# Decoder layer with linear self-attention, masked cross-attention and routed experts

A Trainium2 kernel in raw Bass, and a series of changes to it. Each change is traced through the code, then its result is given.

The kernel carries eight batches through three stages: A is self-attention with random exponential features, B is masked cross-attention, and C routes tokens to the top experts out of eight. One iteration runs A for batch i, B for batch i − 1 and C for batch i − 2, and each of the tensor, scalar, vector and Pool engines walks the same step list and takes the steps it owns. The sync engine issues all loads, the tensor engine fills PSUM banks, the scalar and vector engines evacuate them, and the Pool engine helps to transform the results in SBUF. `Count` semaphores start two batches ahead, so that `at` waits for a producer and `back` waits for an earlier reader; `Landing` does the same for DMAs. Constant regions are set once by memsets counted on `presets` and `vector_presets`, and the expert weights are split into high and low parts during the first two iterations.

## The inputs

The reference program's inputs, by name, type and shape:

~~~text
x: float32 [8, 112, 256]
ctx_1024: float32 [8, 375, 256]
mask_Bx1x1xS2_ik0: int32 [8, 1, 1, 375]
L0_attn_Wq: float32 [256, 256]
L0_attn_bq: float32 [256]
L0_attn_Wk: float32 [256, 256]
L0_attn_bk: float32 [256]
L0_attn_Wv: float32 [256, 256]
L0_attn_bv: float32 [256]
L0_attn_Wo: float32 [256, 256]
L0_attn_bo: float32 [256]
L0_attn_orf: float32 [64, 16]
L0_xattn_fc_w: float32 [256, 256]
L0_xattn_fc_b: float32 [256]
L0_ffn_router_w: float32 [8, 256]
L0_ffn_up_proj: float32 [8, 256, 512]
L0_ffn_down_proj: float32 [8, 256, 256]
~~~

## The kernel

This version passes the check below. Parts that the changes do not touch are left out, as marked.

~~~python
from contextlib import ExitStack
import concourse.bass as bass
from concourse import mybir
F32 = mybir.dt.float32
F16 = mybir.dt.float16
I32 = mybir.dt.int32
U32 = mybir.dt.uint32
ACT = mybir.ActivationFunctionType
ALU = mybir.AluOpType
AX_X = mybir.AxisListType.X
B, T, D = 8, 112, 256
S2, CH = 375, 125
NC = S2 // CH
H, DH, M = 16, 16, 64
KT = D // 128
E, DE = 8, 256
PAIRS = H // 2
QUADS = H // 4
V1 = DH + 1
FEATURE_EPS = 1e-6
LN_EPS = 1e-5
SHIFT = 64.0
BIG = 60000.0
WSCALE = 64.0
EXPERTS = (["up_a0", "up_b0", "up_a1", "up_b1"]
           + [f"{s}{e - 2 * (s == 'down')}" for e in range(2, E) for s in ("up_a", "up_b", "down")]
           + ["gap", f"down{E - 2}", f"down{E - 1}", "finish", "store"])
MAIN = """
    B.max0 A.qk B.max1 C B.max2 C.route1 A.v B.max3 C A.k_features B.max4 C C.route2 B.max5 C A.q_features B.max6 C
    A.high0 B.max7 C B.shift C C A.kv B.unit0 B.unit1 C A.read B.unit2 B.unit3 C A.low0 A.normalize B.unit4 A.high1 B.unit5 C
    A.low1 A.turn B.unit6 B.unit7 C A.low2 B.unit8 A.output B.unit9 C A.low3 B.unit10 B.unit11 C A.apply B.gather C
    B.normalize C B.turn C A.pack B.output C C B.apply C C C B.turn_x C C B.logits C C C
"""
def order():
    experts = iter(EXPERTS)
    steps = [("C", next(experts)) if s == "C" else tuple(s.split(".")) for s in MAIN.split()]
    assert next(experts, None) is None
    return steps
ORDER = order()
LAG = {"A": 0, "B": 1, "C": 2}
class Count:
    def __init__(self, nc, ctx, name, per=1):
        self.sem = ctx.enter_context(nc.semaphore(name))
        self.per = per
        nc.sync.sem_inc(self.sem, 2 * self.per)
    def at(self, b, k=None):
        return b * self.per + (2 * self.per + (self.per if k is None else k))
    def back(self, b, depth=1):
        return b * self.per + (3 - depth) * self.per
class Landing:
    def __init__(self, nc, ctx, name, n=1):
        self.rise = 16 * n
        self.sem = [ctx.enter_context(nc.semaphore(f"{name}{p}")) for p in range(2)]
        for s in self.sem:
            nc.sync.sem_inc(s, self.rise)
    def at(self, b, p):
        return (b - p) * (self.rise // 2) + 2 * self.rise
    def back(self, b, p):
        return (b - p) * (self.rise // 2) + self.rise
def build(nc, x_rows, x_cols, ctx_cols, ctx_rows, mask, w_q, w_k, w_v, w_o, w_fc, b_qk, b_v, b_o, b_fc,
          orf_rows, w_router, w_experts, ident, picks, out):
    with ExitStack() as ctx:
        def sb(name, shape, dt=F32):
            return ctx.enter_context(nc.sbuf_tensor(name, shape, dt))
        def bank(name):
            return ctx.enter_context(nc.psum_tensor(name, [128, 512], F32))
        def sem(name):
            return ctx.enter_context(nc.semaphore(name))
# ... lines 69 to 74 left out
        EW = KT * 2 * DE + DE // 128 * D
        NX = 3
# ... lines 77 to 113 left out
        NP = 4
# ... lines 115 to 139 left out
        NH = 4
# ... lines 141 to 160 left out
        def count(name, per=1):
            return Count(nc, ctx, name, per)
# ... lines 163 to 188 left out
        x2t_mm, x2h_ready, x2l_ready, lg_mm, lg_ready = count("x2t_mm"), count("x2h_ready"), count("x2l_ready"), count("lg_mm"), count("lg_ready")
        route = count("route", 8)
        ee_ready, gate_ready = count("ee_ready"), count("gate_ready")
        hd_high, hd_low = count("hd_high", E), count("hd_low", E)
        up_mm, th_ready, w1_ready, hd_ready = (count(n, E) for n in ("up_mm", "th_ready", "w1_ready", "hd_ready"))
        dn_mm, acc_ready = count("dn_mm", E), count("acc_ready", E)
        stc_ready, mvc_ready, rsc_ready = count("stc_ready"), count("mvc_ready"), count("rsc_ready", 2)
        y_ready = count("y_ready")
        waited = sem("waited")
        def hold(eng, sem_, value):
            eng.wait_ge(sem_, value)
            eng.sem_inc(waited, 1)
        PRESETS = 13
        block = ctx.enter_context(nc.Block())
        def iteration(steps, i, half, stages):
            for stage, step in ORDER:
                if step in EXPERTS and "W" in stages:
                    n = EXPERTS.index(step)
                    if ("W", "split") in steps and n % 6 == 1 and n // 6 < E // 2:
                        steps["W", "split"](i * (E // 2) + n // 6)
                elif stage in stages and (stage, step) in steps:
                    steps[stage, step](i - LAG[stage], (half - LAG[stage]) % 2)
        def pipeline(eng, steps):
            iteration(steps, 0, 0, "AW")
            iteration(steps, 1, 1, "ABW")
            with eng.Fori(2, B - 1, 2) as i:
                iteration(steps, i, 0, "ABC")
                iteration(steps, i + 1, 1, "ABC")
            iteration(steps, B, B % 2, "BC")
            iteration(steps, B + 1, (B + 1) % 2, "C")
        @block.sync
        def _(sp):
            def load_x(b, p):
                sp.wait_ge(xbo_ready.sem, xbo_ready.back(b, 2))
                sp.wait_ge(v_mm.sem, v_mm.back(b, 2))
                sp.dma_start(xc[:, p], x_cols[bass.ds(b, 1)].rearrange("o p k t -> (o p) k t")).then_inc(x_in.sem[p], 16)
                sp.dma_start(xr[0:T, p, :], x_rows[bass.ds(b, 1)].rearrange("o t d -> (o t) d")).then_inc(x_in.sem[p], 16)
            def load_context(b, p):
                sp.wait_ge(kp_low.sem, kp_low.back(b, 2))
                for r in range(3):
                    sp.dma_start(kc[32 * r:32 * r + 32, p], ctx_cols[bass.ds(b, 1)].rearrange("o r g s -> (o r) g s")).then_inc(ctx_in.sem[p], 16)
                sp.wait_ge(pv_mm.sem, pv_mm.back(b, 2))
                sp.dma_start(vx[:, p], ctx_rows[bass.ds(b, 1)].rearrange("o s c h v -> (o s) c h v")).then_inc(v_in.sem[p], 16)
                sp.wait_ge(s_mm.sem, s_mm.back(b, 2))
                sp.dma_start(kp[97:98, p], mask_h[0:1, bass.ds(b * S2, S2)].rearrange("o (u s) -> o u s", u=1).to_broadcast([1, PAIRS, S2])).then_inc(mrow_in.sem[p], 16)
            for dst, src, done in (
                    (wqk[:, 0], w_q, qk_weights_in), (wqk[:, 1], w_k, qk_weights_in), (bqk[:], b_qk, qk_weights_in),
                    (orf[:], orf_rows, qk_weights_in), (wv[:], w_v, v_weights_in), (bv[:], b_v, v_weights_in),
                    (idn[:], ident, consts_in), (pick[:], picks, consts_in), (mask_i[:], mask, mask_in)):
                if src is w_v:
                    sp.wait_ge(presets, 1)
                    load_x(0, 0)
                sp.dma_start(dst, src).then_inc(done, 16)
            sp.wait_ge(mask_ready, 1)
            sp.wait_ge(presets, PRESETS)
            load_context(0, 0)
            for dst, src in ((bo[0:T], b_o), (wo[:], w_o), (wr[:], w_router), (wfc[:], w_fc), (bfc[0:T], b_fc)):
                sp.dma_start(dst, src).then_inc(tail_weights_in, 16)
            for e in range(2):
                sp.dma_start(wex[:, e % NX], w_experts[:, e]).then_inc(experts_in[e], 16)
            load_x(1, 1)
            load_context(1, 1)
            for e in range(2, E):
                if e >= NX:
                    sp.wait_ge(low_weights, 1 + e - NX + 1)
                sp.dma_start(wex[:, e % NX], w_experts[:, e]).then_inc(experts_in[e], 16)
            with sp.Fori(2, B - 1, 2) as b:
                load_x(b, 0)
                load_context(b, 0)
                load_x(b + 1, 1)
                load_context(b + 1, 1)
            for b in (B - 2, B - 1):
                sp.wait_ge(y_out.sem[b % 2], y_out.at(b, b % 2))
        @block.tensor
        def _(pe):
            def a_qk(b, p):
                if isinstance(b, int) and b == 0:
                    pe.wait_ge(qk_weights_in, 4 * 16)
                pe.wait_ge(x_in.sem[p], x_in.at(b, p))
                pe.wait_ge(ra_ready.sem, ra_ready.back(b))
                for n in range(2):
# ... lines 270 to 275 left out
            def a_v(b, p):
                if isinstance(b, int) and b == 0:
                    pe.wait_ge(v_weights_in, 2 * 16)
                pe.wait_ge(qp_ready.sem, qp_ready.back(b))
                for k in range(KT):
                    mm = nc.tensor.matmul(pa[1][0:T, 0:D], xc[:, p, k], wv[:, k], start=(k == 0), stop=(k == KT - 1))
                mm.then_inc(v_mm.sem, 1)
            def a_k_features(b, p):
                pe.wait_ge(squares.sem, squares.at(b))
                for i in range(2):
                    if i == 1:
                        pe.wait_ge(v_ready.sem, v_ready.at(b))
                    for t in (2 * i, 2 * i + 1):
                        mm = nc.tensor.matmul(pa[i][0:T, (t % 2) * 256:(t % 2) * 256 + 256], qk[:, 1, t], orf[:],
                                              start=True, stop=True)
                    mm.then_inc(kf_mm.sem, 1)
            def a_q_features(b, p):
                for u in range(2):
                    pe.wait_ge(kf_exp.sem, kf_exp.at(b, u + 1))
                    mm = nc.tensor.matmul(pa[u][:, 0:4 * T], orf[:, u * 128:u * 128 + 128],
                                          qk[:, 0].rearrange("p t n -> p (t n)"), start=True, stop=True)
                    mm.then_inc(qf_mm.sem, 1)
            def a_kv(b, p):
                pe.wait_ge(kf_ready.sem, kf_ready.at(b))
                pe.wait_ge(qf_exp.sem, qf_exp.at(b, 1))
                for h in range(H):
                    r, c = 64 * (h % 2), h * V1
                    mm = nc.tensor.matmul(pa[0][r:r + 64, c:c + V1], kf[0:T, h * M:(h + 1) * M], v1[:, h],
                                          start=True, stop=True)
                mm.then_inc(kv_mm.sem, 1)
            def a_read(b, p):
                pe.wait_ge(bd_ready.sem, bd_ready.at(b))
                pe.wait_ge(qf_ready.sem, qf_ready.at(b))
                for j in range(PAIRS):
                    r, c = 64 * (j % 2), j // 2
                    mm = nc.tensor.matmul(pa[1][r:r + 64, c * T:(c + 1) * T], bd[:, j], qf[:, j % 2, j // 2],
                                          start=True, stop=True)
                mm.then_inc(ao_mm.sem, 1)
            def a_normalize(b, p):
                if isinstance(b, int) and b == 0:
                    pe.wait_ge(consts_in, 2 * 16)
                pe.wait_ge(ao_ready.sem, ao_ready.at(b))
                for c in range(4):
                    mm = nc.tensor.transpose(pa[0][0:T, c * 128:c * 128 + 128], ao[:, c], idn[:])
                mm.then_inc(aot_mm.sem, 1)
            def a_turn(b, p):
                pe.wait_ge(an_ready.sem, an_ready.at(b))
                for k in range(KT):
                    mm = nc.tensor.transpose(pa[1][:, k * T:(k + 1) * T], an[:, k * 128:k * 128 + 128], idn[0:T, 0:T])
                mm.then_inc(ant_mm.sem, 1)
            def a_output(b, p):
                if isinstance(b, int) and b == 0:
                    pe.wait_ge(tail_weights_in, 5 * 16)
                pe.wait_ge(ant_ready.sem, ant_ready.at(b))
                for k in range(KT):
                    mm = nc.tensor.matmul(pa[0][0:T, 0:D], ant[:, k], wo[:, k], start=(k == 0), stop=(k == KT - 1))
                mm.then_inc(wo_mm.sem, 1)
            def a_pack(b, p):
                pe.wait_ge(qs_ready.sem, qs_ready.at(b))
                if isinstance(b, int) and b == 0:
                    pe.wait_ge(ident_ready, 1)
                dst = pa[1][:, 0:PAIRS * T // 2].bitcast(F16)
                for g in range(PAIRS):
                    mm = nc.tensor.transpose(dst[:, g * T:(g + 1) * T], qs[:, g], idh[0:T, 0:T])
                mm.then_inc(qp_mm.sem, 1)
            def b_max(n):
                def step(b, p):
                    if n == 0:
                        pe.wait_ge(qp_ready.sem, qp_ready.at(b))
# ... lines 345 to 355 left out
            def b_shift(b, p):
                pe.wait_ge(nm_ready.sem, nm_ready.at(b))
                for n in range(2):
                    dst = psc[n][:, 0:8 * T // 2].bitcast(F16)
                    for h in range(8):
                        mm = nc.tensor.transpose(dst[96:97, h * T:(h + 1) * T], nm[:, 8 * n + h:8 * n + h + 1],
                                                 idh[0:T, 0:T], tile_position=(0, 96))
                    mm.then_inc(nmt_mm.sem, 1)
# ... lines 364 to 373 left out
            def b_unit(u):
                def step(b, p):
                    q, c = u // NC, u % NC
                    if u < 2:
# ... lines 378 to 388 left out
            def b_gather(b, p):
                values(b, p, QUADS * NC - 1)
            def b_normalize(b, p):
                pe.wait_ge(bo2_ready.sem, bo2_ready.at(b))
                for c in range(4):
                    mm = nc.tensor.transpose(psc[0][0:T, c * 128:c * 128 + 128], bo2[:, c], idn[:])
                mm.then_inc(bot_mm.sem, 1)
            def b_turn(b, p):
                pe.wait_ge(bn_ready.sem, bn_ready.at(b))
                for k in range(KT):
                    mm = nc.tensor.transpose(psc[1][:, k * T:(k + 1) * T], bn[:, k * 128:k * 128 + 128], idn[0:T, 0:T])
                mm.then_inc(bnt_mm.sem, 1)
            def b_output(b, p):
                pe.wait_ge(bnt_ready.sem, bnt_ready.at(b))
                for k in range(KT):
                    mm = nc.tensor.matmul(psc[0][0:T, 0:D], bnt[:, k], wfc[:, k], start=(k == 0), stop=(k == KT - 1))
                mm.then_inc(fc_mm.sem, 1)
            def b_turn_x(b, p):
                pe.wait_ge(x2_ready.sem, x2_ready.at(b))
                for k in range(KT):
                    mm = nc.tensor.transpose(psc[1][:, k * T:(k + 1) * T], x2[:, p, k * 128:k * 128 + 128], idn[0:T, 0:T])
                mm.then_inc(x2t_mm.sem, 1)
            def b_logits(b, p):
# ... lines 412 to 420 left out
                mm.then_inc(lg_mm.sem, 1)
            def c_up(e, half):
                def step(b, p):
                    if half == 0:
                        if e == 0:
# ... lines 426 to 431 left out
                    for m in (2 * half, 2 * half + 1):
                        n = 0
                        for ws, xs in ((wex_l, x2h), (wex_h, x2l), (wex_h, x2h)):
                            for k in range(KT):
# ... lines 436 to 438 left out
                                n += 1
                    if half:
                        mm.then_inc(up_mm.sem, 1)
                return step
            def c_down(e):
                def step(b, p):
                    pe.wait_ge(hd_low.sem, hd_low.at(b, e + 1))
                    if e == 0:
                        pe.wait_ge(acc_ready.sem, acc_ready.back(b))
                    else:
                        pe.wait_ge(acc_ready.sem, acc_ready.at(b, e))
                    n = 0
                    for hs, ws in ((hd_l, wex_h), (hd_h, wex_l), (hd_h, wex_h)):
                        for k in range(2):
                            c = KT * 2 * DE + k * D
                            mm = nc.tensor.matmul(pd[0:T, 0:D], hs[:, e % NH, k * T:(k + 1) * T], ws[:, e, c:c + D],
                                                  start=(n == 0), stop=(n == 5))
                            n += 1
                    mm.then_inc(dn_mm.sem, 1)
                return step
            pe.wait_ge(presets, PRESETS)
            pe.wait_ge(vector_presets, 2)
            pipeline(pe, {
                ("A", "qk"): a_qk, ("A", "v"): a_v, ("A", "k_features"): a_k_features, ("A", "q_features"): a_q_features,
                ("A", "kv"): a_kv, ("A", "read"): a_read, ("A", "normalize"): a_normalize, ("A", "turn"): a_turn,
                ("A", "output"): a_output, ("A", "pack"): a_pack,
                ("B", "shift"): b_shift, ("B", "gather"): b_gather, ("B", "normalize"): b_normalize, ("B", "turn"): b_turn,
                ("B", "output"): b_output, ("B", "turn_x"): b_turn_x, ("B", "logits"): b_logits,
            } | {("B", f"max{n}"): b_max(n) for n in range(H // 2)} | {("B", f"unit{u}"): b_unit(u) for u in range(QUADS * NC)}
              | {("C", f"up_{'ab'[h]}{e}"): c_up(e, h) for e in range(E) for h in range(2)}
              | {("C", f"down{e}"): c_down(e) for e in range(E)})
        @block.scalar
        def _(act):
            def a_qk(b, p):
                act.wait_ge(qk_ready.sem, qk_ready.at(b))
                act.wait_ge(qf_mm.sem, qf_mm.back(b))
                nc.scalar.activation(qk[64:128].rearrange("p n t m -> p (n t m)"), qk[0:64].rearrange("p n t m -> p (n t m)"),
                                     ACT.Square).then_inc(squares.sem, 1)
            def a_high(n):
                def step(b, p):
                    act.wait_ge(ctx_in.sem[p], ctx_in.at(b, p))
                    act.wait_ge(s_mm.sem, s_mm.back(b, 2))
                    g = slice(4 * n, 4 * n + 4)
                    nc.scalar.copy(kp[0:96, p, g].rearrange("p g s -> p (g s)"),
                                   kc[:, p, g].rearrange("p g s -> p (g s)")).then_inc(kp_high.sem, 1)
                return step
            def a_k_features(b, p):
                for i in range(2):
                    act.wait_ge(kf_mm.sem, kf_mm.at(b, i + 1))
                    act.wait_ge(kv_mm.sem, kv_mm.back(b))
                    nc.scalar.activation(kf[0:T, i * 512:i * 512 + 512], pa[i][0:T, 0:512], ACT.Exp,
                                         scale=0.5).then_inc(kf_exp.sem, 1)
            def a_q_features(b, p):
                for u in range(2):
                    act.wait_ge(qf_mm.sem, qf_mm.at(b, u + 1))
                    act.wait_ge(ao_mm.sem, ao_mm.back(b))
                    nc.scalar.activation(qf[:, u].rearrange("p t n -> p (t n)"), pa[u][:, 0:4 * T], ACT.Exp,
                                         scale=0.5).then_inc(qf_exp.sem, 1)
            def a_kv(b, p):
                act.wait_ge(kv_mm.sem, kv_mm.at(b))
                act.wait_ge(ao_mm.sem, ao_mm.back(b))
                kv = pa[0][:, 0:PAIRS * 2 * V1].rearrange("p (j d) -> p j d", d=2 * V1)
                nc.scalar.copy(bd[0:64, :, 0:V1], kv[0:64, :, 0:V1]).then_inc(bd_ready.sem, 1)
                nc.scalar.copy(bd[64:128, :, V1:2 * V1], kv[64:128, :, V1:2 * V1]).then_inc(bd_ready.sem, 1)
            def a_read(b, p):
                act.wait_ge(ao_mm.sem, ao_mm.at(b))
                act.wait_ge(aot_mm.sem, aot_mm.back(b))
                nc.scalar.copy(ao[:].rearrange("p c t -> p (c t)"), pa[1][:, 0:4 * T]).then_inc(ao_ready.sem, 1)
            def a_turn(b, p):
                act.wait_ge(ant_mm.sem, ant_mm.at(b))
                act.wait_ge(wo_mm.sem, wo_mm.back(b))
                nc.scalar.copy(ant[:].rearrange("p k t -> p (k t)"), pa[1][:, 0:KT * T]).then_inc(ant_ready.sem, 1)
            def b_shift(b, p):
                for n in range(2):
                    act.wait_ge(nmt_mm.sem, nmt_mm.at(b, n + 1))
                    src = psc[n][:, 0:8 * T // 2].bitcast(F16)
                    nc.scalar.copy(qp[96:97, p, 4 * n:4 * n + 4].rearrange("p g h t -> p (g h t)"),
                                   src[96:97, 0:8 * T]).then_inc(nmrow_ready.sem, 1)
            def b_unit(u):
                def step(b, p):
                    act.wait_ge(s_mm.sem, s_mm.at(b, u + 1))
                    if u >= NP:
                        act.wait_ge(pv_mm.sem, pv_mm.at(b, u - NP + 1))
                    else:
                        act.wait_ge(pv_mm.sem, pv_mm.back(b))
                    nc.scalar.activation(pr[:, u % NP], psc[u % 2][0:CH, 0:4 * T], ACT.Exp,
                                         scale=1.0 / 16.0).then_inc(p_ready.sem, 1)
                return step
            def b_gather(b, p):
                act.wait_ge(pv_mm.sem, pv_mm.at(b))
                act.wait_ge(bot_mm.sem, bot_mm.back(b))
                nc.scalar.copy(bo2[:].rearrange("p c t -> p (c t)"), ppv[:, 0:4 * T]).then_inc(bo2_ready.sem, 1)
            def b_turn(b, p):
                act.wait_ge(bnt_mm.sem, bnt_mm.at(b))
                act.wait_ge(fc_mm.sem, fc_mm.back(b))
                nc.scalar.copy(bnt[:].rearrange("p k t -> p (k t)"), psc[1][:, 0:KT * T]).then_inc(bnt_ready.sem, 1)
            def b_turn_x(b, p):
                act.wait_ge(x2t_mm.sem, x2t_mm.at(b))
                act.wait_ge(up_mm.sem, up_mm.back(b, 2))
                nc.scalar.copy(x2h[:, p].rearrange("p k t -> p (k t)"), psc[1][:, 0:KT * T]).then_inc(x2h_ready.sem, 1)
            def c_route1(b, p):
                act.wait_ge(route.sem, route.at(b, 2))
                nc.scalar.activation(ee[:], m8[:, 0:2], ACT.Exp, bias=nm0[:, 0:1]).then_inc(ee_ready.sem, 1)
            def tanh(b, p, e):
                act.wait_ge(up_mm.sem, up_mm.at(b, e + 1))
                if e >= 2:
                    act.wait_ge(w1_ready.sem, w1_ready.at(b, e - 1))
                else:
                    act.wait_ge(w1_ready.sem, w1_ready.back(b))
                nc.scalar.activation(th[:, e % 2], pu[e % 2][:, 0:2 * T], ACT.Tanh, scale=0.5 / WSCALE).then_inc(th_ready.sem, 1)
            def high(b, p, e):
                act.wait_ge(hd_ready.sem, hd_ready.at(b, e + 1))
                if e >= NH:
                    act.wait_ge(dn_mm.sem, dn_mm.at(b, e - NH + 1))
                else:
                    act.wait_ge(dn_mm.sem, dn_mm.back(b))
                nc.scalar.copy(hd_h[:, e % NH], hd[:, e % 2]).then_inc(hd_high.sem, 1)
            def c_step(*parts):
                def step(b, p):
                    for part, e in parts:
                        part(b, p, e)
                return step
            def c_store(b, p):
                act.wait_ge(y_ready.sem, y_ready.at(b))
                act.dma_start(out[bass.ds(b, 1)].rearrange("o t d -> (o t) d"), yo[:, p]).then_inc(y_out.sem[p], 16)
            def w_split(e):
                if e == 0:
                    act.wait_ge(tail_weights_in, 5 * 16)
                    nc.scalar.mul(wr_h[:].rearrange("p k e -> p (k e)"), wr[:].rearrange("p k e -> p (k e)"),
                                  WSCALE).then_inc(high_weights, 1)
                act.wait_ge(experts_in[e], 16)
                nc.scalar.mul(wex_h[:, e], wex[:, e % NX], WSCALE).then_inc(high_weights, 1)
            act.wait_ge(presets, PRESETS)
            pipeline(act, {
                ("A", "qk"): a_qk, ("A", "high0"): a_high(0), ("A", "high1"): a_high(1), ("A", "k_features"): a_k_features,
                ("A", "q_features"): a_q_features, ("A", "kv"): a_kv, ("A", "read"): a_read, ("A", "turn"): a_turn,
                ("B", "shift"): b_shift, ("B", "gather"): b_gather, ("B", "turn"): b_turn, ("B", "turn_x"): b_turn_x,
                ("C", "route1"): c_route1, ("W", "split"): w_split, ("C", "store"): c_store,
            } | {("B", f"unit{u}"): b_unit(u) for u in range(QUADS * NC)}
              | {("C", "up_b0"): c_step((tanh, 0)), ("C", "up_b1"): c_step((tanh, 1), (high, 0)), ("C", "gap"): c_step((high, E - 1))}
              | {("C", f"up_b{e}"): c_step((tanh, e)) for e in range(2, E)} | {("C", "up_b2"): c_step((high, 1), (tanh, 2))}
              | {("C", f"up_a{e}"): c_step((high, e - 1)) for e in range(3, E)})
        @block.vector
        def _(dve):
            def statistics(b, src, stats, mean_var, st, mv):
                nc.vector.bn_stats(stats[:], src).then_inc(st.sem, 1)
                hold(dve, st.sem, st.at(b))
                nc.vector.bn_aggr(mean_var[0:T], stats[:]).then_inc(mv.sem, 1)
            def normalized(b, src, mean_var, rs, rsr, dst, done):
                dve.wait_ge(rsr.sem, rsr.at(b))
                nc.vector.tensor_scalar(dst, src, mean_var[0:T, 0:1], rs[0:T, 1:2], ALU.subtract, ALU.mult).then_inc(done.sem, 1)
            def a_qk(b, p):
                dve.wait_ge(qk_mm.sem, qk_mm.at(b))
                dve.wait_ge(qf_mm.sem, qf_mm.back(b))
                dst = qk[0:64].rearrange("p n (c w) t -> p (n c) w t", w=2)
                for w in range(2):
                    rows = slice(64 * w, 64 * w + 64)
                    nc.vector.tensor_tensor(dst[:, :, w], pa[0][rows, 0:4 * T].rearrange("p (c t) -> p c t", c=4),
                                            bqk[rows].rearrange("p n c -> p (n c)").unsqueeze(2).to_broadcast([64, 4, T]),
                                            ALU.add).then_inc(qk_ready.sem, 1)
            def a_v(b, p):
                if isinstance(b, int) and b == 0:
                    dve.wait_ge(v_weights_in, 2 * 16)
                dve.wait_ge(v_mm.sem, v_mm.at(b))
                dve.wait_ge(kv_mm.sem, kv_mm.back(b))
                nc.vector.tensor_tensor(v1[:, :, 0:DH], pa[1][0:T, 0:D].rearrange("p (h d) -> p h d", h=H),
                                        bv[:].rearrange("p (h d) -> p h d", h=H), ALU.add).then_inc(v_ready.sem, 1)
            def a_low(n):
                def step(b, p):
                    dve.wait_ge(kp_high.sem, kp_high.at(b, n // 2 + 1))
                    g = slice(2 * n, 2 * n + 2)
                    nc.vector.tensor_tensor(kp[64:96, p, g], kc[64:96, p, g], kp[64:96, p, g],
                                            ALU.subtract).then_inc(kp_low.sem, 1)
                return step
            def a_normalize(b, p):
                dve.wait_ge(aot_mm.sem, aot_mm.at(b))
                sums = pa[0][0:T, 0:512].rearrange("p (j r) -> p j r", j=PAIRS)[:, :, 0:2 * V1].rearrange(
                    "p j (h d) -> p j h d", h=2)
                nc.vector.reciprocal(rda[:].rearrange("p (j h) -> p j h", h=2), sums[:, :, :, DH]).then_inc(rda_ready.sem, 1)
                dve.wait_ge(rda_ready.sem, rda_ready.at(b))
                dve.wait_ge(ant_mm.sem, ant_mm.back(b))
# ... lines 620 to 622 left out
            def a_output(b, p):
                dve.wait_ge(wo_mm.sem, wo_mm.at(b))
                dve.wait_ge(xbo_ready.sem, xbo_ready.at(b))
                dve.wait_ge(x1_ready.sem, x1_ready.back(b))
                nc.vector.tensor_tensor(ra[:], pa[0][0:T, 0:D], xbo[0:T], ALU.add).then_inc(ra_ready.sem, 1)
                dve.wait_ge(ra_ready.sem, ra_ready.at(b))
                statistics(b, ra[:], sta, mva, sta_ready, mva_ready)
            def a_apply(b, p):
# ... lines 631 to 637 left out
                dve.wait_ge(qs_ready.sem, qs_ready.at(b, 1))
                nc.vector.tensor_tensor(qs[:, :, 32:64], x1_v, qs[:, :, 0:32], ALU.subtract).then_inc(qs_ready.sem, 1)
            def a_pack(b, p):
                dve.wait_ge(qp_mm.sem, qp_mm.at(b))
                dve.wait_ge(s_mm.sem, s_mm.back(b, 2))
                src = pa[1][:, 0:PAIRS * T // 2].bitcast(F16).rearrange("p (g t) -> p g t", g=PAIRS)
                for h in range(2):
                    nc.vector.tensor_scalar(qp[:, p, :, h], src, pick[:, h:h + 1], None, ALU.mult).then_inc(qp_ready.sem, 1)
            def b_max(n):
                def step(b, p):
                    for h in (2 * n, 2 * n + 1):
                        dve.wait_ge(max_mm.sem, max_mm.at(b, h + 1))
                        if h == 0:
                            dve.wait_ge(nm_ready.sem, nm_ready.back(b))
                        nc.vector.tensor_reduce(mx[:, h:h + 1], psc[h % 2][0:T, 0:S2], AX_X, ALU.max).then_inc(max_ready.sem, 1)
                return step
            def b_shift(b, p):
                dve.wait_ge(max_ready.sem, max_ready.at(b))
                dve.wait_ge(nmt_mm.sem, nmt_mm.back(b))
                nc.vector.tensor_scalar(nm[:], mx[:], -1.0 / SHIFT, None, ALU.mult).then_inc(nm_ready.sem, 1)
            def b_normalize(b, p):
                dve.wait_ge(bot_mm.sem, bot_mm.at(b))
                sums = psc[0][0:T, 0:512].rearrange("p (h r) -> p h r", h=H)
                nc.vector.reciprocal(rdb[:].unsqueeze(2), sums[:, :, DH:V1]).then_inc(rdb_ready.sem, 1)
                dve.wait_ge(rdb_ready.sem, rdb_ready.at(b))
                dve.wait_ge(bnt_mm.sem, bnt_mm.back(b))
                nc.vector.tensor_tensor(bn[:].rearrange("p (h d) -> p h d", h=H), sums[:, :, 0:DH],
                                        rdb[:].unsqueeze(2).to_broadcast([T, H, DH]), ALU.mult).then_inc(bn_ready.sem, 1)
            def b_output(b, p):
                dve.wait_ge(fc_mm.sem, fc_mm.at(b))
                dve.wait_ge(x1b_ready.sem, x1b_ready.at(b))
                dve.wait_ge(x2_ready.sem, x2_ready.back(b))
                nc.vector.tensor_tensor(rb[:], psc[0][0:T, 0:D], x1b[0:T], ALU.add).then_inc(rb_ready.sem, 1)
                dve.wait_ge(rb_ready.sem, rb_ready.at(b))
                statistics(b, rb[:], stb, mvb, stb_ready, mvb_ready)
            def b_apply(b, p):
                normalized(b, rb[:], mvb, rsb, rsb_ready, x2[:, p], x2_ready)
            def b_turn_x(b, p):
                dve.wait_ge(x2h_ready.sem, x2h_ready.at(b))
                nc.vector.tensor_tensor(x2l[:, p].rearrange("p k t -> p (k t)"), psc[1][:, 0:KT * T],
                                        x2h[:, p].rearrange("p k t -> p (k t)"), ALU.subtract).then_inc(x2l_ready.sem, 1)
            def b_logits(b, p):
                dve.wait_ge(lg_mm.sem, lg_mm.at(b))
                dve.wait_ge(route.sem, route.back(b))
                nc.vector.tensor_scalar(lg[:], psc[0][0:T, 0:E], 1.0 / WSCALE, None, ALU.mult).then_inc(lg_ready.sem, 1)
            def c_route1(b, p):
                hold(dve, lg_ready.sem, lg_ready.at(b))
                nc.vector.max(m8[:], lg[:]).then_inc(route.sem, 1)
                dve.wait_ge(route.sem, route.at(b, 1))
                nc.vector.tensor_scalar(nm0[:], m8[:, 0:1], -1.0, None, ALU.mult).then_inc(route.sem, 1)
                nc.vector.max_index(i8[:], m8[:], lg[:]).then_inc(route.sem, 1)
                dve.wait_ge(route.sem, route.at(b, 3))
                nc.vector.tensor_copy(i8f[:], i8[:, 0:2]).then_inc(route.sem, 1)
# ... lines 691 to 730 left out
            def c_step(*parts):
                def step(b, p):
                    for part, e in parts:
                        part(b, p, e)
                return step
            def c_finish(b, p):
                gated(b, p, E - 1)
                dve.wait_ge(acc_ready.sem, acc_ready.at(b))
                statistics(b, acc[:, (E - 1) % 2], stc, mvc, stc_ready, mvc_ready)
            def c_store(b, p):
                dve.wait_ge(y_out.sem[p], y_out.back(b, p))
                normalized(b, acc[:, (E - 1) % 2], mvc, rsc, rsc_ready, yo[:, p], y_ready)
            def w_split(e):
                if e == 0:
                    dve.wait_ge(high_weights, 1)
                    nc.vector.scalar_tensor_tensor(out=wr_l[:].rearrange("p k e -> p (k e)"), in0=wr[:].rearrange("p k e -> p (k e)"),
                                                   scalar=WSCALE, in1=wr_h[:].rearrange("p k e -> p (k e)"),
                                                   op0=ALU.mult, op1=ALU.subtract).then_inc(low_weights, 1)
                dve.wait_ge(high_weights, e + 2)
                nc.vector.scalar_tensor_tensor(out=wex_l[:, e], in0=wex[:, e % NX], scalar=WSCALE, in1=wex_h[:, e],
                                               op0=ALU.mult, op1=ALU.subtract).then_inc(low_weights, 1)
            dve.wait_ge(mask_in, 16)
            nc.vector.tensor_scalar(mask_h[:], mask_i[:], 0.0, -BIG, ALU.is_equal, ALU.mult).then_inc(mask_ready, 1)
            nc.vector.memset(ppv[:], 0.0).then_inc(vector_presets, 1)
            nc.vector.memset(v1[:, :, DH:V1], 1.0).then_inc(vector_presets, 1)
            dve.wait_ge(consts_in, 2 * 16)
            nc.vector.tensor_copy(idh[:], idn[:]).then_inc(ident_ready, 1)
            dve.wait_ge(presets, PRESETS)
            dve.wait_ge(qk_weights_in, 4 * 16)
            pipeline(dve, {
                ("A", "qk"): a_qk, ("A", "v"): a_v, ("A", "normalize"): a_normalize, ("A", "output"): a_output,
                ("A", "apply"): a_apply, ("A", "pack"): a_pack,
                ("B", "shift"): b_shift, ("B", "normalize"): b_normalize, ("B", "output"): b_output, ("B", "apply"): b_apply,
                ("B", "turn_x"): b_turn_x, ("B", "logits"): b_logits, ("W", "split"): w_split,
                ("C", "route1"): c_route1, ("C", "route2"): c_route2, ("C", "finish"): c_finish, ("C", "store"): c_store,
            } | {("A", f"low{n}"): a_low(n) for n in range(4)} | {("B", f"max{n}"): b_max(n) for n in range(H // 2)}
              | {("C", "up_a1"): c_step((hidden, 0)), ("C", "up_a2"): c_step((hidden, 1)), ("C", "gap"): c_step((gated, E - 3)),
                 ("C", f"down{E - 1}"): c_step((gated, E - 2))}
              | {("C", f"down{e - 2}"): c_step((hidden, e)) for e in range(2, E)}
              | {("C", f"up_a{e + 3}"): c_step((gated, e)) for e in range(E - 3)})
        @block.gpsimd
        def _(pool):
            def inverse_root(b, mv, mean_var, rs, rsr):
                hold(pool, mv.sem, mv.at(b))
                nc.gpsimd.tensor_scalar(rs[:, 0:1], mean_var[:, 1:2], LN_EPS, 1.0, ALU.add, ALU.mult).then_inc(rsr.sem, 1)
                pool.wait_ge(rsr.sem, rsr.at(b, 1))
                nc.gpsimd.tensor_tensor(rs[:, 1:2], rs[:, 0:1], pick[:, 2 + E:3 + E], ALU.pow).then_inc(rsr.sem, 1)
            def a_k_features(b, p):
                for i in range(2):
                    hold(pool, kf_exp.sem, kf_exp.at(b, i + 1))
                    nc.gpsimd.tensor_scalar(kf[:, i * 512:i * 512 + 512], kf[:, i * 512:i * 512 + 512], FEATURE_EPS, 1.0,
                                            ALU.add, ALU.mult).then_inc(kf_ready.sem, 1)
            def a_q_features(b, p):
                for u in range(2):
                    hold(pool, qf_exp.sem, qf_exp.at(b, u + 1))
                    nc.gpsimd.tensor_scalar(qf[:, u], qf[:, u], FEATURE_EPS, 1.0, ALU.add, ALU.mult).then_inc(qf_ready.sem, 1)
            def a_kv(b, p):
                pool.wait_ge(x_in.sem[p], x_in.at(b, p))
                pool.wait_ge(ra_ready.sem, ra_ready.back(b))
                if isinstance(b, int) and b == 0:
                    pool.wait_ge(tail_weights_in, 5 * 16)
                nc.gpsimd.tensor_tensor(xbo[:], xr[:, p], bo[:], ALU.add).then_inc(xbo_ready.sem, 1)
            def a_output(b, p):
                inverse_root(b, mva_ready, mva, rsa, rsa_ready)
            def b_shift(b, p):
                pool.wait_ge(x1_ready.sem, x1_ready.at(b))
                pool.wait_ge(rb_ready.sem, rb_ready.back(b))
                nc.gpsimd.tensor_tensor(x1b[:], x1[:, p], bfc[:], ALU.add).then_inc(x1b_ready.sem, 1)
            def b_output(b, p):
                inverse_root(b, mvb_ready, mvb, rsb, rsb_ready)
            def low(e):
                def step(b, p):
                    pool.wait_ge(hd_high.sem, hd_high.at(b, e + 1))
                    if e >= NH:
                        pool.wait_ge(dn_mm.sem, dn_mm.at(b, e - NH + 1))
                    else:
                        pool.wait_ge(dn_mm.sem, dn_mm.back(b))
                    nc.gpsimd.tensor_tensor(hd_l[:, e % NH], hd[:, e % 2], hd_h[:, e % NH], ALU.subtract).then_inc(hd_low.sem, 1)
                return step
            def c_finish(b, p):
                inverse_root(b, mvc_ready, mvc, rsc, rsc_ready)
            for n, (ap, value) in enumerate((
                    (xr[96:128], 0.0), (kf[96:128], 0.0), (bo[96:128], 0.0), (bfc[96:128], 0.0), (x1[96:128], 0.0),
                    (mva[:], 1.0), (mvb[:], 1.0), (mvc[:], 1.0), (bd[:], 0.0), (qs[:, :, 96:128], 0.0),
                    (kp[96:128], 0.0), (qs[:, :, 97:98], BIG), (kp[96:97], SHIFT))):
                if n:
                    pool.wait_ge(presets, n)
                nc.gpsimd.memset(ap, value).then_inc(presets, 1)
            pool.wait_ge(presets, PRESETS)
            pool.wait_ge(consts_in, 2 * 16)
            pipeline(pool, {
                ("A", "k_features"): a_k_features, ("A", "q_features"): a_q_features, ("A", "kv"): a_kv,
                ("A", "output"): a_output, ("B", "shift"): b_shift, ("B", "output"): b_output, ("C", "finish"): c_finish,
                ("C", "up_b1"): low(0), ("C", "up_b2"): low(1), ("C", "gap"): low(E - 1),
            } | {("C", f"up_a{e + 1}"): low(e) for e in range(2, E - 1)})
def kernel(**inputs):
    import numpy as np
# ... lines 828 to 831 left out
    def rows128(w):
        return w.reshape(-1, 128, w.shape[-1]).transpose(1, 0, 2)
    def every_token(v):
        return np.broadcast_to(v, (T, D))
# ... lines 836 to 867 left out
    for name, a in arrays.items():
        a = np.ascontiguousarray(a)
        feeds[f"in_{name}"] = a
        args[name] = nc.dram_tensor(f"in_{name}", a.shape, mybir.dt.from_np(a.dtype), kind="ExternalInput").ap()
    args["out"] = nc.dram_tensor("out", (B, T, D), F32, kind="ExternalOutput").ap()
# ... lines 873 to 876 left out
~~~

## The check

Each version is built for the chip and then run in the instruction-level simulator with its race detector on. The run must end, and the outputs must be finite and agree with the reference within bounds. A version can fail by a data race (a PSUM bank conflict among them), a semaphore race, a deadlock, NaN or inf, wrong values, a read of memory that it has not written, or a refusal by the build. The simulator fills memory that was never written with NaN and refuses most reads of bytes that still belong to an earlier tile.

## Change 1, to the kernel above

~~~diff
--- before.py
+++ after.py
@@ -456,8 +456,6 @@
                             n += 1
                     mm.then_inc(dn_mm.sem, 1)
                 return step
-            pe.wait_ge(presets, PRESETS)
-            pe.wait_ge(vector_presets, 2)
             pipeline(pe, {
                 ("A", "qk"): a_qk, ("A", "v"): a_v, ("A", "k_features"): a_k_features, ("A", "q_features"): a_q_features,
                 ("A", "kv"): a_kv, ("A", "read"): a_read, ("A", "normalize"): a_normalize, ("A", "turn"): a_turn,
~~~

The change removes the tensor engine's two waits ahead of its `pipeline` call, on `presets` at `PRESETS` and on `vector_presets` at 2. Two things are to be checked: whether the memset of `ppv` is complete before the first matmul that writes `ppv`, and whether the presets of `v1` and `bd` are complete before `a_kv` and `a_read` first read them.

`nc.vector.memset(ppv[:], 0.0)` stands on the vector engine's queue before its `pipeline` call. Matmuls into `ppv` come from `values`, which `b_unit` and `b_gather` call, so they belong to stage B. Stage B opens in iteration 1 with `B.max0`, where the tensor engine meets `pe.wait_ge(qp_ready.sem, qp_ready.at(b))`. The vector engine's `a_pack` raises `qp_ready`, many instructions behind the memset, and the Trainium skill's PSUM page states that the VectorE queue is strict FIFO. Passing that wait for batch 0 puts the memset in the past.

The memset of `v1[:, :, DH:V1]` precedes `a_v` on the same queue, with the `idh` copy and the two adds of `a_qk` between. `a_v` raises `v_ready`, and `a_k_features` waits on `v_ready.at(b)` at `i == 1`, ahead of `a_kv`.

`bd` is the ninth of 13 Pool memsets. The scalar engine passes `act.wait_ge(presets, PRESETS)` before any step, so both copies that raise `bd_ready` follow all 13, and `a_read` waits on `bd_ready.at(b)`. `qs` and `kp` hold presets too: `a_pack` waits on `qs_ready` and stage B on `qp_ready`, both raised by the vector engine after its own `dve.wait_ge(presets, PRESETS)`. Each preset that the tensor engine reads is complete before its first use.

Verdict: it passes the check.

Result: the version passed the check.

## Change 2, on top of change 1

~~~diff
--- before.py
+++ after.py
@@ -25,18 +25,35 @@
 EXPERTS = (["up_a0", "up_b0", "up_a1", "up_b1"]
            + [f"{s}{e - 2 * (s == 'down')}" for e in range(2, E) for s in ("up_a", "up_b", "down")]
            + ["gap", f"down{E - 2}", f"down{E - 1}", "finish", "store"])
+FIRST = """
+    A.qk A.v A.k_features W A.q_features W A.kv A.read W A.normalize A.turn A.output A.apply A.high0 A.low0 A.high1
+    A.low1 A.pack A.low2 A.low3 W
+"""
+SECOND = """
+    B.max0 A.qk B.max1 B.max2 A.v B.max3 A.k_features B.max4 B.max5 A.q_features B.max6
+    A.high0 B.max7 W B.shift A.kv B.unit0 B.unit1 A.read B.unit2 B.unit3 A.low0 A.normalize B.unit4 A.high1 B.unit5
+    A.low1 A.turn B.unit6 B.unit7 W A.low2 B.unit8 A.output B.unit9 A.low3 B.unit10 B.unit11 A.apply B.gather
+    B.normalize W B.turn A.pack B.output W B.apply B.turn_x B.logits
+"""
 MAIN = """
     B.max0 A.qk B.max1 C B.max2 C.route1 A.v B.max3 C A.k_features B.max4 C C.route2 B.max5 C A.q_features B.max6 C
     A.high0 B.max7 C B.shift C C A.kv B.unit0 B.unit1 C A.read B.unit2 B.unit3 C A.low0 A.normalize B.unit4 A.high1 B.unit5 C
     A.low1 A.turn B.unit6 B.unit7 C A.low2 B.unit8 A.output B.unit9 C A.low3 B.unit10 B.unit11 C A.apply B.gather C
     B.normalize C B.turn C A.pack B.output C C B.apply C C C B.turn_x C C B.logits C C C
 """
-def order():
-    experts = iter(EXPERTS)
-    steps = [("C", next(experts)) if s == "C" else tuple(s.split(".")) for s in MAIN.split()]
-    assert next(experts, None) is None
+DRAIN = """
+    B.max0 B.max1 C B.max2 C.route1 B.max3 C B.max4 C C.route2 B.max5 C B.max6 C
+    B.max7 C B.shift C C B.unit0 B.unit1 C B.unit2 B.unit3 C B.unit4 B.unit5 C
+    B.unit6 B.unit7 C B.unit8 B.unit9 C B.unit10 B.unit11 C B.gather C
+    B.normalize C B.turn C B.output C C B.apply C C C B.turn_x C C B.logits C C C
+"""
+LAST = "C.route1 C.route2" + " C" * len(EXPERTS)
+def order(text):
+    experts, splits = iter(EXPERTS), iter(range(E))
+    steps = [("C", next(experts)) if s == "C" else ("W", next(splits)) if s == "W" else tuple(s.split("."))
+             for s in text.split()]
+    assert ("C", "gap") not in steps or next(experts, None) is None
     return steps
-ORDER = order()
 LAG = {"A": 0, "B": 1, "C": 2}
 class Count:
     def __init__(self, nc, ctx, name, per=1):
@@ -198,24 +215,22 @@
         def hold(eng, sem_, value):
             eng.wait_ge(sem_, value)
             eng.sem_inc(waited, 1)
-        PRESETS = 13
+        PRESETS, VECTOR_PRESETS = 11, 4
         block = ctx.enter_context(nc.Block())
-        def iteration(steps, i, half, stages):
-            for stage, step in ORDER:
-                if step in EXPERTS and "W" in stages:
-                    n = EXPERTS.index(step)
-                    if ("W", "split") in steps and n % 6 == 1 and n // 6 < E // 2:
-                        steps["W", "split"](i * (E // 2) + n // 6)
-                elif stage in stages and (stage, step) in steps:
+        def iteration(steps, text, i, half):
+            for stage, step in order(text):
+                if stage == "W" and ("W", "split") in steps:
+                    steps["W", "split"](i * (E // 2) + step)
+                elif (stage, step) in steps:
                     steps[stage, step](i - LAG[stage], (half - LAG[stage]) % 2)
         def pipeline(eng, steps):
-            iteration(steps, 0, 0, "AW")
-            iteration(steps, 1, 1, "ABW")
+            iteration(steps, FIRST, 0, 0)
+            iteration(steps, SECOND, 1, 1)
             with eng.Fori(2, B - 1, 2) as i:
-                iteration(steps, i, 0, "ABC")
-                iteration(steps, i + 1, 1, "ABC")
-            iteration(steps, B, B % 2, "BC")
-            iteration(steps, B + 1, (B + 1) % 2, "C")
+                iteration(steps, MAIN, i, 0)
+                iteration(steps, MAIN, i + 1, 1)
+            iteration(steps, DRAIN, B, B % 2)
+            iteration(steps, LAST, B + 1, (B + 1) % 2)
         @block.sync
         def _(sp):
             def load_x(b, p):
@@ -304,6 +319,8 @@
                                           start=True, stop=True)
                 mm.then_inc(kv_mm.sem, 1)
             def a_read(b, p):
+                if isinstance(b, int) and b == 0:
+                    pe.wait_ge(presets, PRESETS)
                 pe.wait_ge(bd_ready.sem, bd_ready.at(b))
                 pe.wait_ge(qf_ready.sem, qf_ready.at(b))
                 for j in range(PAIRS):
@@ -567,6 +584,8 @@
                 act.wait_ge(experts_in[e], 16)
                 nc.scalar.mul(wex_h[:, e], wex[:, e % NX], WSCALE).then_inc(high_weights, 1)
             act.wait_ge(presets, PRESETS)
+            act.wait_ge(consts_in, 2 * 16)
+            nc.scalar.copy(idh[:], idn[:]).then_inc(ident_ready, 1)
             pipeline(act, {
                 ("A", "qk"): a_qk, ("A", "high0"): a_high(0), ("A", "high1"): a_high(1), ("A", "k_features"): a_k_features,
                 ("A", "q_features"): a_q_features, ("A", "kv"): a_kv, ("A", "read"): a_read, ("A", "turn"): a_turn,
@@ -747,13 +766,15 @@
                 dve.wait_ge(high_weights, e + 2)
                 nc.vector.scalar_tensor_tensor(out=wex_l[:, e], in0=wex[:, e % NX], scalar=WSCALE, in1=wex_h[:, e],
                                                op0=ALU.mult, op1=ALU.subtract).then_inc(low_weights, 1)
+            nc.vector.memset(kp[96:128], 0.0).then_inc(vector_presets, 1)
+            dve.wait_ge(vector_presets, 1)
+            nc.vector.memset(kp[96:97], SHIFT).then_inc(vector_presets, 1)
+            nc.vector.memset(ppv[:], 0.0).then_inc(vector_presets, 1)
+            nc.vector.memset(v1[:, :, DH:V1], 1.0).then_inc(vector_presets, 1)
             dve.wait_ge(mask_in, 16)
             nc.vector.tensor_scalar(mask_h[:], mask_i[:], 0.0, -BIG, ALU.is_equal, ALU.mult).then_inc(mask_ready, 1)
-            nc.vector.memset(ppv[:], 0.0).then_inc(vector_presets, 1)
-            nc.vector.memset(v1[:, :, DH:V1], 1.0).then_inc(vector_presets, 1)
+            dve.wait_ge(presets, PRESETS)
             dve.wait_ge(consts_in, 2 * 16)
-            nc.vector.tensor_copy(idh[:], idn[:]).then_inc(ident_ready, 1)
-            dve.wait_ge(presets, PRESETS)
             dve.wait_ge(qk_weights_in, 4 * 16)
             pipeline(dve, {
                 ("A", "qk"): a_qk, ("A", "v"): a_v, ("A", "normalize"): a_normalize, ("A", "output"): a_output,
@@ -810,7 +831,7 @@
             for n, (ap, value) in enumerate((
                     (xr[96:128], 0.0), (kf[96:128], 0.0), (bo[96:128], 0.0), (bfc[96:128], 0.0), (x1[96:128], 0.0),
                     (mva[:], 1.0), (mvb[:], 1.0), (mvc[:], 1.0), (bd[:], 0.0), (qs[:, :, 96:128], 0.0),
-                    (kp[96:128], 0.0), (qs[:, :, 97:98], BIG), (kp[96:97], SHIFT))):
+                    (qs[:, :, 97:98], BIG))):
                 if n:
                     pool.wait_ge(presets, n)
                 nc.gpsimd.memset(ap, value).then_inc(presets, 1)
~~~

The change gives each pipeline phase its own step text, moves the `kp` presets to the vector engine and the `idh` copy to the scalar engine, and adds a `presets` wait in `a_read`. Two things are to be checked: whether both `kp` memsets finish before `load_context` writes `kp[97:98]`, and whether the `W` steps let every wait on `experts_in`, `high_weights` and `low_weights` be met.

The vector engine now opens with four memsets: `kp[96:128]`, then after `dve.wait_ge(vector_presets, 1)` the row `kp[96:97]`, then `ppv` and `v1`. Behind them stands the `mask_h` instruction that raises `mask_ready`, and the sync engine waits for that before `load_context(0, 0)`. The wait at 1 proves the wide memset finished. The narrow one touches row 96 only and lies three instructions ahead of the mask instruction on a queue that the Trainium skill's PSUM page calls strict FIFO. Both precede the write of `kp[97:98]`.

`FIRST` and `SECOND` hold four `W` tokens each, so `i * (E // 2) + step` yields experts 0 to 3, then 4 to 7. Scalar split e brings `high_weights` to e + 2, exactly what vector split e awaits. The loads of experts 0 to 2 need no split. A later load e waits for `low_weights` at e − 1, reached by `wr_l` plus splits 0 to e − 3, which stand earlier in both texts. Split 0's tail weights need `presets` at 11, and the Pool list holds 11 memsets. Every wait is met.

Verdict: it passes the check.

Result: the version passed the check.

## Change 3, on top of change 2

~~~diff
--- before.py
+++ after.py
@@ -246,16 +246,18 @@
                 sp.dma_start(vx[:, p], ctx_rows[bass.ds(b, 1)].rearrange("o s c h v -> (o s) c h v")).then_inc(v_in.sem[p], 16)
                 sp.wait_ge(s_mm.sem, s_mm.back(b, 2))
                 sp.dma_start(kp[97:98, p], mask_h[0:1, bass.ds(b * S2, S2)].rearrange("o (u s) -> o u s", u=1).to_broadcast([1, PAIRS, S2])).then_inc(mrow_in.sem[p], 16)
+            sp.dma_start(wqk[:, 0], w_q).then_inc(qk_weights_in, 16)
+            sp.dma_start(xc[:, 0], x_cols[0]).then_inc(x_in.sem[0], 16)
             for dst, src, done in (
-                    (wqk[:, 0], w_q, qk_weights_in), (wqk[:, 1], w_k, qk_weights_in), (bqk[:], b_qk, qk_weights_in),
-                    (orf[:], orf_rows, qk_weights_in), (wv[:], w_v, v_weights_in), (bv[:], b_v, v_weights_in),
-                    (idn[:], ident, consts_in), (pick[:], picks, consts_in), (mask_i[:], mask, mask_in)):
-                if src is w_v:
-                    sp.wait_ge(presets, 1)
-                    load_x(0, 0)
+                    (wqk[:, 1], w_k, qk_weights_in), (bqk[:], b_qk, qk_weights_in), (orf[:], orf_rows, qk_weights_in),
+                    (wv[:], w_v, v_weights_in), (bv[:], b_v, v_weights_in), (mask_i[:], mask, mask_in),
+                    (idn[:], ident, consts_in), (pick[:], picks, consts_in)):
                 sp.dma_start(dst, src).then_inc(done, 16)
+            sp.wait_ge(presets, 1)
+            sp.dma_start(xr[0:T, 0, :], x_rows[0]).then_inc(x_in.sem[0], 16)
             sp.wait_ge(mask_ready, 1)
             sp.wait_ge(presets, PRESETS)
+            sp.wait_ge(vector_presets, VECTOR_PRESETS)
             load_context(0, 0)
             for dst, src in ((bo[0:T], b_o), (wo[:], w_o), (wr[:], w_router), (wfc[:], w_fc), (bfc[0:T], b_fc)):
                 sp.dma_start(dst, src).then_inc(tail_weights_in, 16)
@@ -311,6 +313,8 @@
                                           qk[:, 0].rearrange("p t n -> p (t n)"), start=True, stop=True)
                     mm.then_inc(qf_mm.sem, 1)
             def a_kv(b, p):
+                if isinstance(b, int) and b == 0:
+                    pe.wait_ge(vector_presets, VECTOR_PRESETS)
                 pe.wait_ge(kf_ready.sem, kf_ready.at(b))
                 pe.wait_ge(qf_exp.sem, qf_exp.at(b, 1))
                 for h in range(H):
~~~

The change reorders the opening loads, splits the first `load_x` into two separately placed DMAs, and adds waits on `vector_presets` before `load_context(0, 0)` and in `a_kv`. Two things are to be checked: whether `x_in.sem[0]` and `qk_weights_in` still reach their awaited values only when all their data has landed, and whether every opening wait can be met by work not queued behind it.

`load_x` puts 2 × 16 on `x_in.sem[p]` per batch, a rise of 32, so `x_in.sem[0]` starts at 32 and `at(0, 0)` is 64. The opening still adds two 16s, from `xc[:, 0]` and from `xr[0:T, 0, :]`. Batch 2 cannot add early: `load_x` waits on `xbo_ready.back(b, 2)`, raised by Pool after it passed `x_in.at(0, 0)`. `qk_weights_in` receives `w_q`, `w_k`, `b_qk` and `orf_rows`, 4 × 16 = 64, the awaited value. The Trainium skill's DMA page says that only the full count means all data landed, and here each wait takes the full sum.

Ten DMAs, among them `mask_i`, `idn` and `pick`, are issued before the sync engine's first wait, `presets` at 1. Pool's 11 memsets wait only on `presets`. The vector engine's four memsets wait only on the first of themselves, and its mask instruction needs only `mask_in`. So `presets`, `mask_ready` and `vector_presets` at 4 all rise without any load queued behind them, and `a_kv` awaits the same four memsets. The skipped `load_x` waits asked for one `per` of counts that start at two.

Verdict: it passes the check.

Result: the version passed the check.
